# A change to a kernel

A Trainium2 kernel in raw Bass. Each change is traced through the code before it is run; then its result is given, and at the end why.

## The inputs

From the reference program:

~~~python
kernel_name = 'mk_metaformer_d1_conv_nhwc128_r4_08de2f'
~~~

The reference program's inputs, by name, type and shape:

~~~text
x: float32 [16, 56, 56, 32]
L0_conv_w_qkv: float32 [32, 96]
L0_conv_b_qkv: float32 [96]
L0_conv_w_proj: float32 [32, 32]
L0_conv_b_proj: float32 [32]
L0_conv_rel_table: float32 [169, 4]
L0_ffn_router_w: float32 [32, 8]
L0_ffn_router_b: float32 [8]
L0_ffn_expert_w: float32 [8, 32, 32]
L0_ffn_expert_b: float32 [8, 32]
~~~

## The kernel

This version passes the check below. Parts that the changes do not touch are left out, as marked.

~~~python
from contextlib import ExitStack
import numpy as np
import concourse.bass as bass
from concourse import mybir
F32 = mybir.dt.float32
F32R = mybir.dt.float32r
BF16 = mybir.dt.bfloat16
ALU = mybir.AluOpType
ACT = mybir.ActivationFunctionType
AX = mybir.AxisListType.X
IMAGES, SIDE, C = 16, 56, 32
WS, SHIFT, HEADS = 7, 3, 4
D = C // HEADS
SCALE = float(D) ** -0.5
N = WS * WS
E = 8
UNITS = 16
ROWS = 2 * SIDE
A = 4
Q = 16
TOK = A * WS
COLS = Q * N
HALF = COLS // 2
EVEN = N + 1
PAD = 64
SLOT = 32
HN = HEADS * N
GROUPS = 4
LN1_EPS, LN2_EPS = 1e-6, 1e-5
BELOW_ALL = -3.0e38
ROW_CUTS = ((0, 48), (48, 53), (53, 56))
COL_CUTS = ((0, 25), (25, 28))
TRANSFERS = 2 * len(ROW_CUTS) * len(COL_CUTS)
PRE_FILLS = 12
TOKEN_FILLS = 5
WEIGHT_FILLS = 19
AHEAD = 6
MIX_PRODUCTS = (5, 9, 13, 16)
SHIFT_STEP = 2
TOP2_STEPS = 22
PROBS_STEP = 15
GAP_STEP = 9
NORM1 = ("load", "norm1_center", "norm1_square", "norm1_scale")
PRE_ORDER = ("keep", "xt", "xt", "prepare", "qk", "qk", "qk", "qk", "place", "v", "v", "ob", "ob", "obt", "obt")
LATE = ("replicate", "wt", "mix", "mix_drain", "final", "store")
SIDE_TASKS = {
# ... lines 47 to 53 left out
    (8, 2): [("mix", 10), ("top2", 0)], (9, 0): [("mix", 11)], (9, 1): [("top2", 1)],
    (9, 2): [("mix", 12), ("mix_drain", 0)], (10, 0): [("top2", 2), ("mix", 13)], (10, 1): [("top2", 3), ("ob", 0)],
    (10, 2): [("mix", 14), ("top2_exp", 0)], (11, 0): [("mix", 15), ("top2", 4)], (11, 1): [("ob", 1), ("top2", 5)],
    (11, 2): [("mix", 16)], (12, 0): [("mix_drain", 1), ("top2", 6)], (12, 1): [("obt", 0), ("norm1_center", 0)],
    (12, 2): [("final", 0), ("top2", 7)], (13, 0): [("final", 1)], (13, 1): [("norm1_square", 0)],
    (13, 2): [("obt", 1), ("store", 0)], (14, 0): [("norm1_scale", 0)],
}
class Unit:
    def __init__(self, n, slab, par, number=None):
        self.n, self.slab, self.par = n, slab, par
        self.number = number
    def has_before(self, back):
        return self.number is None or self.number >= back
    def has_after(self):
        return self.number is None or self.number < UNITS - 1
    def after(self):
        return Unit(self.n + 1, None, None)
    def before(self, back):
        return Unit(self.n - back, None, None)
def fixed(n):
    return Unit(n, n // 2, n % 2, n)
def in_loop(it, offset):
    return Unit(it * 2 + offset, it + offset // 2, offset % 2)
def macro_step(older, post, att, ahead, next_unit):
    def side(place):
        for name, i in SIDE_TASKS.get(place, ()):
            unit = (next_unit if name in NORM1 else ahead if name in PRE_ORDER else
                    older if name in LATE else post)
            if unit is not None:
                yield name, unit, i
    for s in range(Q):
        yield "scores", att, s
        yield from side((s, 0))
        unit, q = (att, s + AHEAD) if s + AHEAD < Q else (ahead, s + AHEAD - Q)
        if unit is not None:
            yield "maximum", unit, q
            if q % 4 == 3:
                yield "split", unit, q // 4
        if s % 4 == 1:
            unit = att if s > 1 else post
            if unit is not None:
                yield "invert", unit, 2 * ((s // 4 - 1) % GROUPS) + 1
        yield from side((s, 1))
        yield "pv", att, s
        if s % 4 == SHIFT_STEP:
            g = (s // 4 + 1) % GROUPS
            if g or ahead is not None:
                yield "shift", att if g else ahead, g
        if s % 4 == 0:
            unit = att if s else post
            if unit is not None:
                yield "spread_sums", unit, (s // 4 - 1) % GROUPS
                yield "invert", unit, 2 * ((s // 4 - 1) % GROUPS)
        yield from side((s, 2))
        if s % 4 == 3:
            yield "pv_drain", att, s // 4
def program(eng):
    unit = [fixed(n) for n in range(UNITS)] + [None, None]
    for name in NORM1:
        yield name, unit[0], 0
    for k, name in enumerate(PRE_ORDER):
        yield name, unit[0], PRE_ORDER[:k].count(name)
        if name == "keep":
            yield "load", unit[1], 0
    for name in NORM1[1:]:
        yield name, unit[1], 0
    for q in range(AHEAD):
        yield "maximum", unit[0], q
        if q == 3:
            yield "split", unit[0], 0
    yield "shift", unit[0], 0
    yield from macro_step(None, None, *unit[0:3])
    yield from macro_step(None, *unit[0:4])
    yield from macro_step(*unit[0:5])
    yield from macro_step(*unit[1:6])
    with eng.Fori(0, (UNITS - 6) // 2) as it:
        near = [in_loop(it, 2 + k) for k in range(6)]
        yield from macro_step(*near[0:5])
        yield from macro_step(*near[1:6])
    yield from macro_step(*unit[UNITS - 4:UNITS + 1])
    yield from macro_step(*unit[UNITS - 3:UNITS + 2])
    tasks = [task for place in sorted(SIDE_TASKS) for task in SIDE_TASKS[place]]
    yield "spread_sums", unit[UNITS - 1], GROUPS - 1
    yield "invert", unit[UNITS - 1], 2 * GROUPS - 2
    yield "invert", unit[UNITS - 1], 2 * GROUPS - 1
    for name, i in tasks:
        if name not in NORM1 + PRE_ORDER:
            yield name, unit[UNITS - 2] if name in LATE else unit[UNITS - 1], i
    for name, i in tasks:
        if name in LATE:
            yield name, unit[UNITS - 1], i
def shape_constants():
    jj, ii = np.arange(N) // WS, np.arange(N) % WS
    late = lambda t: (t >= WS - SHIFT).astype(int)
    mask = np.zeros((128, 4, PAD), np.float32)
    for kind in range(4):
        for g in range(2):
            region = late(ii) * (kind & 1) + 2 * late(jj) * ((kind >> 1) & g)
            mask[PAD * g:PAD * g + N, kind, :N] = np.where(region[:, None] != region[None, :], -100.0, 0.0)
    shift_sel = np.zeros((128, 4, 2, 2, PAD), np.float32)
    for part in range(2):
        for q in range(4):
            for a in range(A):
                shift_sel[16 * part + 4 * q + a, q, a // 2, a % 2, :N] = 1.0
    weight_sel = np.zeros((96, 2, A, 4, C), np.float32)
    for part in range(3):
        for a in range(A):
            for e in range(E):
                weight_sel[32 * part + 8 * a + e, e // 4, a, e % 4, :] = 1.0
    first3 = np.zeros((128, 128), np.float32)
    first3[:3] = 1.0
    rank = np.tile(np.arange(E, 0, -1, dtype=np.float32), (128, 1))
    return {
        "ident": np.eye(128, dtype=np.float32), "mask": mask, "rank": rank,
        "identb": np.eye(128, dtype=np.float32), "first3": first3, "shift_sel": shift_sel,
        "weight_sel": weight_sel,
    }
CONST_COLS = {"ident": 128, "mask": 4 * PAD, "rank": E}
CONST_BF16_COLS = {"identb": 128, "first3": 128, "shift_sel": 4 * 2 * 128, "weight_sel": E * 128}
WEIGHT_COLS = {"wq": 128, "wk": 128, "biases": 4, "wv": 4 * C, "w_proj_o": 2 * C, "w_proj_b": 4 * 128,
               "wr": A * E, "rb": E, "bv_raw": C, "eb_raw": 128, "we": 2 * C}
def side_by_side(parts, cols):
    whole = np.zeros((128, sum(cols.values())), np.float32)
    c0 = 0
    for name, n in cols.items():
        flat = parts[name].reshape(parts[name].shape[0], n)
        whole[:flat.shape[0], c0:c0 + n] = flat
        c0 += n
    return whole
def laid_out_weights(w_qkv, b_qkv, w_proj, b_proj, router_w, router_b, expert_w, expert_b):
    zeros = lambda *shape: np.zeros(shape, np.float32)
    wq, wk = zeros(A, C, A, C), zeros(A, C, A, C)
# ... lines 186 to 212 left out
def metaformer_block(nc, x, weights, rel_table, consts, consts_bf16, out):
    with ExitStack() as ctx:
        def sb(name, shape, dt=F32):
            return ctx.enter_context(nc.sbuf_tensor(name, shape, dt))
        def bank(name):
            return ctx.enter_context(nc.psum_tensor(name, [128, 512], F32))
# ... lines 219 to 227 left out
        ident, identb, first3 = part["ident"], part["identb"], part["first3"]
# ... lines 229 to 232 left out
        wq, wk = part["wq"], part["wk"]
# ... lines 234 to 248 left out
        bv = sb("bv", [128, Q, C], BF16)
# ... lines 250 to 255 left out
        xt = sb("xt", [128, Q, WS, WS])
# ... lines 257 to 261 left out
        obt = [sb(f"obt{i}", [128, 2, 8, N]) for i in range(2)]
# ... lines 263 to 282 left out
        ps_max, ps_scores, ps_pv = bank("ps_max"), bank("ps_scores"), bank("ps_pv")
        ps_pre, ps_acc = bank("ps_pre"), bank("ps_acc")
        ps_token, ps_weight = bank("ps_token"), [bank(f"ps_weight{i}") for i in range(2)]
        per_unit = {
            "x_loaded": 16 * TRANSFERS, "x_kept_ready": 16, "out_stored": 16 * TRANSFERS,
            "sum1": 1, "mean1": 1, "centered1": 1, "squared1": 1, "sqsum1": 1, "var1": 1,
            "rstd1": 1, "normed1": 1,
            "sum2": 1, "mean2": 1, "centered2": 1, "squared2": 1, "sqsum2": 1, "var2": 1,
            "rstd2": 1, "normed2": 1,
# ... lines 292 to 302 left out
        def sem(name):
            return ctx.enter_context(nc.semaphore(name))
        x_loaded = sem("x_loaded")
# ... lines 306 to 323 left out
        pre_filled = sem("pre_filled")
        pre_drained = sem("pre_drained")
# ... lines 326 to 328 left out
        max_taken = sem("max_taken")
# ... lines 330 to 361 left out
        def upto(name, unit, i=None):
            k = per_unit[name]
            return unit.n * k + (k if i is None else i + 1)
        def over(s, n):
            return s.unsqueeze(2).to_broadcast([s.shape[0], s.shape[1], n])
        def pieces(dram, tile, unit):
            view = tile.rearrange("p j k c -> p (j k) c")
            for b in range(2):
                for r0, r1 in ROW_CUTS:
                    for c0, c1 in COL_CUTS:
                        h = (r0 + SHIFT) % SIDE
                        w = (TOK * unit.par + c0 + SHIFT) % SIDE
                        yield (view[SIDE * b + r0:SIDE * b + r1, c0:c1, :],
                               dram[unit.slab * 2 + b, h:h + r1 - r0, w:w + c1 - c0, :])
        def rel_loads():
            line = (2 * WS - 1) * HEADS
            for g in range(2):
                for mj in range(WS):
                    row = PAD * g + mj * WS
                    yield (rel_raw[row:row + WS, :, :, :].rearrange("p i j h -> p i (j h)"),
                           bass.AP(rel_table.tensor, rel_table.offset + mj * HEADS, [[line, WS], [line, WS], [1, WS * HEADS]]))
        rel_list = list(rel_loads())
        block = ctx.enter_context(nc.Block())
        @block.sync
        def _(sp):
            def load(v, _):
                if v.has_before(1):
                    sp.wait_ge(centered1, upto("centered1", v.before(1)))
                    sp.wait_ge(x_kept_ready, upto("x_kept_ready", v.before(1)))
                for tile, dram in pieces(x, xin, v):
                    sp.dma_start(tile, dram).then_inc(x_loaded, 16)
            def keep(v, _):
                sp.wait_ge(x_loaded, upto("x_loaded", v))
                if v.has_before(2):
                    sp.wait_ge(token_drained, upto("token_drained", v.before(2), 1))
                sp.dma_start(x_kept[v.par].rearrange("p j k c -> p (j k c)"),
                             xin.rearrange("p j k c -> p (j k c)")).then_inc(x_kept_ready, 16)
            def place(v, _):
                sp.wait_ge(pre_drained, upto("pre_drained", v, 5))
                if v.has_before(2):
                    sp.wait_ge(scores_filled, upto("scores_filled", v.before(2)))
                if v.number == 0:
                    sp.wait_ge(zeroed, 1)
                    sp.wait_ge(zeroed_even, 1)
                if v.number == 1:
                    sp.wait_ge(zeroed_odd, 1)
                for h in range(HEADS):
                    for a in range(A):
                        r = slice(C * a + D * h, C * a + D * h + D)
                        sp.dma_start(qbd[v.par][r, :, h, :], qp[r, :, :]).then_inc(q_placed, 16)
                for a in range(A):
                    r = slice(C * a, C * a + C)
                    sp.dma_start(kz[v.par][r, :, a, :], kp[r, :, :]).then_inc(k_placed, 16)
            def replicate(w, _):
                sp.wait_ge(token_drained, upto("token_drained", w, 3))
                if w.has_before(1):
                    sp.wait_ge(mixed, upto("mixed", w.before(1)))
                for a in range(A):
                    for e in range(4):
                        sp.dma_start(x4[C * e:C * e + C, a, :], x2t[C * a:C * a + C, :]).then_inc(x4_ready, 16)
            def store(w, _):
                sp.wait_ge(weight_drained, upto("weight_drained", w))
                for tile, dram in pieces(out, x2[w.par], w):
                    sp.dma_start(dram, tile).then_inc(out_stored, 16)
            for step, unit, i in program(sp):
                if step == "load":
                    load(unit, i)
                elif step == "keep":
                    keep(unit, i)
                elif step == "place":
                    place(unit, i)
                elif step == "replicate":
                    replicate(unit, i)
                elif step == "store":
                    store(unit, i)
            sp.wait_ge(out_stored, UNITS * per_unit["out_stored"])
        @block.gpsimd
        def _(pool):
            def norm1_center(v, _):
                pool.wait_ge(mean1, upto("mean1", v))
                if v.has_before(1):
                    pool.wait_ge(pre_filled, upto("pre_filled", v.before(1), 1))
                nc.gpsimd.tensor_tensor(
                    xc1[:, :, :, :], xin.rearrange("p j k c -> p k j c"),
                    st1[:, 1, :].rearrange("p (j k) -> p k j", j=A).unsqueeze(3).to_broadcast([ROWS, WS, A, C]),
                    ALU.add).then_inc(centered1, 1)
            def norm1_scale(v, _):
                pool.wait_ge(var1, upto("var1", v))
                nc.gpsimd.tensor_tensor(st1[:, 4, :], st1[:, 3, :], minus_half[:, :], ALU.pow).then_inc(rstd1, 1)
                pool.wait_ge(rstd1, upto("rstd1", v))
                pool.wait_ge(squared1, upto("squared1", v))
                xc = xc1[:, :, :, :].rearrange("p k j c -> p (k j) c")
                nc.gpsimd.tensor_tensor(xc, xc, over(st1[:, 4, :], C), ALU.mult).then_inc(normed1, 1)
            def norm2_center(w, _):
                pool.wait_ge(mean2, upto("mean2", w))
                if w.has_before(1):
                    pool.wait_ge(token_filled, upto("token_filled", w.before(1), 3))
                nc.gpsimd.tensor_tensor(
                    xc2[:, :, :, :], x2[w.par].rearrange("p j k c -> p k j c"),
                    st2[:, 1, :].rearrange("p (j k) -> p k j", j=A).unsqueeze(3).to_broadcast([ROWS, WS, A, C]),
                    ALU.add).then_inc(centered2, 1)
            def norm2_scale(w, _):
                pool.wait_ge(var2, upto("var2", w))
                nc.gpsimd.tensor_tensor(st2[:, 4, :], st2[:, 3, :], minus_half[:, :], ALU.pow).then_inc(rstd2, 1)
                pool.wait_ge(rstd2, upto("rstd2", w))
                pool.wait_ge(squared2, upto("squared2", w))
                xc = xc2[:, :, :, :].rearrange("p k j c -> p (k j) c")
                nc.gpsimd.tensor_tensor(xc, xc, over(st2[:, 4, :], C), ALU.mult).then_inc(normed2, 1)
            def invert(u, i):
                g, half = divmod(i, 2)
                quads = slice(2 * half, 2 * half + 2)
                pool.wait_ge(sums_inverted, upto("sums_inverted", u, i))
                pool.wait_ge(pv_drained, upto("pv_drained", u, g))
                if i == 0:
                    if u.has_before(1):
                        pool.wait_ge(projected, upto("projected", u.before(1), 1))
                nc.gpsimd.tensor_tensor(
                    on[:, :, 4 * g + 2 * half:4 * g + 2 * half + 2, :], oe[g % 2][:, quads, :, :].rearrange("p q s n -> p s q n"),
                    rz[g % 2][:, quads, :, :].rearrange("p q s n -> p s q n"), ALU.mult).then_inc(o_normed, 1)
            at = [0]
            def link(ins, w):
                ins.then_inc(top2_step, 1)
                pool.wait_ge(top2_step, upto("top2_step", w, at[0]))
                at[0] += 1
# ... lines 486 to 527 left out
        def _(act):
            def norm1_square(v, _):
                if v.has_before(3):
                    act.wait_ge(sqsum2, upto("sqsum2", v.before(3)))
                else:
                    if v.has_before(1):
                        act.wait_ge(sqsum1, upto("sqsum1", v.before(1)))
                act.wait_ge(centered1, upto("centered1", v))
                nc.scalar.activation(sq[:, :, :, :], xc1[:, :, :, :], ACT.Square).then_inc(squared1, 1)
            def norm2_square(w, _):
                if w.number is None or w.number + 2 < UNITS:
                    act.wait_ge(sqsum1, upto("sqsum1", Unit(w.n + 2, None, None)))
                else:
                    act.wait_ge(sqsum2, upto("sqsum2", w.before(1)))
                act.wait_ge(centered2, upto("centered2", w))
                nc.scalar.activation(sq[:, :, :, :], xc2[:, :, :, :], ACT.Square).then_inc(squared2, 1)
            def xt_drain(v, i):
                act.wait_ge(pre_filled, upto("pre_filled", v, i))
                k0, k1 = (0, 4) if i == 0 else (4, 7)
                if i == 0:
                    if v.has_before(1):
                        act.wait_ge(pre_filled, upto("pre_filled", v.before(1), 7))
                nc.scalar.copy(xt[:, :, k0:k1, :].rearrange("p q k i -> p k q i"),
                                    ps_pre[:, 0:(k1 - k0) * ROWS].rearrange("p (k q i) -> p k q i", q=Q, i=WS)).then_inc(pre_drained, 1)
            def qk_drain(v, i):
                act.wait_ge(pre_filled, upto("pre_filled", v, 2 + i))
                src = ps_pre[:, 0:HALF].rearrange("p (q n) -> p q n", n=N)
                if i < 2:
                    if v.has_before(1):
                        act.wait_ge(q_placed, upto("q_placed", v.before(1)))
                    ins = nc.scalar.activation(qp[:, 8 * i:8 * i + 8, :], src, ACT.Identity,
                                               bias=biases[:, 3:4], scale=SCALE)
                else:
                    if v.has_before(1):
                        act.wait_ge(k_placed, upto("k_placed", v.before(1)))
                    ins = nc.scalar.activation(kp[:, 8 * (i - 2):8 * (i - 2) + 8, 0:N], src, ACT.Identity,
                                               bias=biases[:, 1:2])
                ins.then_inc(pre_drained, 1)
            def v_drain(v, i):
                act.wait_ge(pre_filled, upto("pre_filled", v, 6 + i))
                if v.has_before(2):
                    act.wait_ge(pv_done, upto("pv_done", v.before(2)))
                if v.number == 1:
                    act.wait_ge(odd_v_zeroed, 2)
                for g in range(2):
                    r = slice(PAD * g, PAD * g + N)
                    ins = nc.scalar.copy(
                        vb[v.par][r, 8 * i:8 * i + 8, :, :, D * g:D * g + D].rearrange("p q s h d -> p (q s h) d"),
                        ps_pre[r, :].rearrange("p (t d) -> p t d", d=D))
                ins.then_inc(pre_drained, 1)
            def ob_drain(v, i):
                act.wait_ge(pre_filled, upto("pre_filled", v, 8 + i))
                if i == 0:
                    if v.has_before(1):
                        act.wait_ge(pre_filled, upto("pre_filled", v.before(1)))
                for p in range(2):
                    ins = nc.scalar.copy(obs[:, :, :, i, p, :].rearrange("p i b s -> p b i s"),
                                         ps_pre[:, 256 * p:256 * p + 256].rearrange("p (b i s) -> p b i s", b=2, s=16))
                ins.then_inc(pre_drained, 1)
            def obt_drain(v, i):
                act.wait_ge(pre_filled, upto("pre_filled", v, 10 + i))
                if i == 0:
                    if v.has_before(2):
                        act.wait_ge(projected, upto("projected", v.before(2), 1))
                nc.scalar.copy(
                    obt[v.par][:, :, 4 * i:4 * i + 4, :].rearrange("p s i n -> p i s n"),
                    ps_pre[:, :].rearrange("p (i s n) -> p i s n", s=2, n=PAD)[:, :, :, 0:N]).then_inc(pre_drained, 1)
            def shift_drain(u, g):
                act.wait_ge(shift_turned, upto("shift_turned", u, g))
                if g >= 2:
                    act.wait_ge(scores_filled, upto("scores_filled", u, 4 * (g - 2) + 3))
                else:
                    if u.has_before(1):
                        act.wait_ge(scores_filled, upto("scores_filled", u.before(1), 4 * (g + 2) + 3))
                if u.number == 0 and g == 1:
                    act.wait_ge(zeroed_odd, 1)
                nc.scalar.copy(mr[g % 2][0:32, :], ps_scores[0:32, 0:HN // 2].bitcast(BF16)).then_inc(shift_rows_ready, 1)
            def exponentials(u, q):
                act.wait_ge(scores_filled, upto("scores_filled", u, q))
                if q >= 2:
                    act.wait_ge(pv_done, upto("pv_done", u, q - 2))
                else:
                    if u.has_before(1):
                        act.wait_ge(pv_done, upto("pv_done", u.before(1), q + Q - 2))
                nc.scalar.activation(pt[q % 2][:, :, :, :].rearrange("p s h n -> p (s h n)"),
                                          ps_scores[:, 0:2 * HN], ACT.Exp).then_inc(probs_ready, 1)
            def pv_drain(u, g):
                act.wait_ge(pv_done, upto("pv_done", u, 4 * g + 3))
                if g >= 2:
                    act.wait_ge(o_normed, upto("o_normed", u, 2 * (g - 2) + 1))
                else:
                    if u.has_before(1):
                        act.wait_ge(o_normed, upto("o_normed", u.before(1), 2 * (g + 2) + 1))
                nc.scalar.copy(oe[g % 2][:, :, :, :].rearrange("p q s n -> p (q s n)"), ps_pv[:, 0:HALF]).then_inc(pv_drained, 1)
            def y_drain(w, b):
                act.wait_ge(projected, upto("projected", w, b))
                if b == 0:
                    if w.has_before(2):
                        act.wait_ge(weight_filled, upto("weight_filled", w.before(2)))
                    elif w.has_before(1):
                        act.wait_ge(token_filled, upto("token_filled", w.before(1), 1))
                nc.scalar.activation(
                    ym[:, :, SIDE * b:SIDE * b + SIDE].rearrange("p k (i j) -> p i k j", j=WS),
                    ps_acc[:, 0:HALF].rearrange("p (i k j) -> p i k j", k=WS, j=WS), ACT.Identity,
                    bias=biases[:, 2:3]).then_inc(y_drained, 1)
            def x2t_drain(w, i):
                act.wait_ge(token_filled, upto("token_filled", w, 2 + i))
                if i == 0:
                    if w.has_before(1):
                        act.wait_ge(x4_ready, upto("x4_ready", w.before(1)))
                c0, c1 = (0, 4 * ROWS) if i == 0 else (4 * ROWS, COLS)
                nc.scalar.copy(x2t[:, c0:c1], ps_token[:, 0:c1 - c0]).then_inc(token_drained, 1)
            def top2_exp(w, _):
                act.wait_ge(top2_step, upto("top2_step", w, GAP_STEP))
                nc.scalar.activation(top[:, 3, :], top[:, 2, :], ACT.Exp).then_inc(gap_exp, 1)
            def wt_drain(w, _):
                act.wait_ge(weight_filled, upto("weight_filled", w, 0))
                nc.scalar.copy(wt[:, :], ps_weight[0][0:96, 0:COLS // 2].bitcast(BF16)).then_inc(weight_drained, 1)
            def mix_drain(w, half):
                act.wait_ge(mixed, upto("mixed", w, 2 * half + 1))
                if half == 0:
                    if w.has_after():
                        act.wait_ge(token_filled, upto("token_filled", w.after(), 1))
                    else:
                        act.wait_ge(weight_filled, upto("weight_filled", w.before(1)))
                nc.scalar.copy(ym[:, :, :].rearrange("p k r -> p (k r)")[:, HALF * half:HALF * half + HALF],
                                    ps_acc[:, 0:HALF]).then_inc(sum_drained, 1)
            act.dma_start(const_tile[:, :], consts).then_inc(consts_loaded, 16)
            act.dma_start(weight_tile[:, :], weights).then_inc(weights_loaded, 16)
            act.dma_start(const_bf16_tile[:, :], consts_bf16).then_inc(weights_loaded, 16)
            act.wait_ge(rel_zeroed, 1)
            for dst, src in rel_list:
                act.dma_start(dst, src).then_inc(rel_loaded, 16)
            for step, unit, i in program(act):
                if step == "norm1_square":
                    norm1_square(unit, i)
                elif step == "norm2_square":
                    norm2_square(unit, i)
                elif step == "prepare" and unit.number == 0:
                    act.wait_ge(weights_ready, 1)
                elif step == "xt":
# ... lines 669 to 694 left out
        def _(dve):
            def norm1_center(v, _):
                dve.wait_ge(x_loaded, upto("x_loaded", v))
                if v.has_before(1):
                    dve.wait_ge(centered1, upto("centered1", v.before(1)))
                nc.vector.tensor_reduce(st1[:, 0, :], xin.rearrange("p j k c -> p (j k) c"), AX, ALU.add).then_inc(sum1, 1)
                dve.wait_ge(sum1, upto("sum1", v))
                nc.vector.tensor_scalar(st1[:, 1, :], st1[:, 0, :], -1.0 / C, None, ALU.mult).then_inc(mean1, 1)
            def norm1_scale(v, _):
                dve.wait_ge(squared1, upto("squared1", v))
                if v.has_before(1):
                    dve.wait_ge(normed1, upto("normed1", v.before(1)))
                nc.vector.tensor_reduce(st1[:, 2, :], sq[:, :, :, :].rearrange("p k j c -> p (k j) c"), AX, ALU.add).then_inc(sqsum1, 1)
                dve.wait_ge(sqsum1, upto("sqsum1", v))
                nc.vector.tensor_scalar(st1[:, 3, :], st1[:, 2, :], 1.0 / C, LN1_EPS, ALU.mult, ALU.add).then_inc(var1, 1)
            def norm2_center(w, _):
                dve.wait_ge(token_drained, upto("token_drained", w, 1))
                if w.has_before(1):
                    dve.wait_ge(centered2, upto("centered2", w.before(1)))
                nc.vector.tensor_reduce(st2[:, 0, :], x2[w.par].rearrange("p j k c -> p (j k) c"), AX, ALU.add).then_inc(sum2, 1)
                dve.wait_ge(sum2, upto("sum2", w))
                nc.vector.tensor_scalar(st2[:, 1, :], st2[:, 0, :], -1.0 / C, None, ALU.mult).then_inc(mean2, 1)
            def norm2_scale(w, _):
                dve.wait_ge(squared2, upto("squared2", w))
                if w.has_before(1):
                    dve.wait_ge(normed2, upto("normed2", w.before(1)))
                nc.vector.tensor_reduce(st2[:, 2, :], sq[:, :, :, :].rearrange("p k j c -> p (k j) c"), AX, ALU.add).then_inc(sqsum2, 1)
                dve.wait_ge(sqsum2, upto("sqsum2", w))
                nc.vector.tensor_scalar(st2[:, 3, :], st2[:, 2, :], 1.0 / C, LN2_EPS, ALU.mult, ALU.add).then_inc(var2, 1)
            def maximum(u, q):
                dve.wait_ge(max_filled, upto("max_filled", u, q))
                nc.vector.tensor_reduce(
                    mx[(q // 4) % 2][:, :, q % 4, :],
                    ps_max[0:2 * N, 0:2 * A * EVEN].rearrange("p (s a m) -> p s a m", s=2, a=A)[:, :, :, 0:N], AX, ALU.max).then_inc(max_taken, 1)
            def split(u, g):
                m = mx[g % 2].rearrange("p s q a -> p s (q a)")
                hi, lo = ms[g % 2][:, :, 0, :], ms[g % 2][:, :, 1, :]
                dve.wait_ge(max_taken, upto("max_taken", u, 4 * g + 3))
                if g >= 2:
                    dve.wait_ge(shift_turned, upto("shift_turned", u, g - 2))
                else:
                    if u.has_before(1):
                        dve.wait_ge(shift_turned, upto("shift_turned", u.before(1), g + 2))
                nc.vector.tensor_scalar(hi, m, -1.0, None, ALU.mult).then_inc(shift_rounded, 1)
                dve.wait_ge(shift_rounded, upto("shift_rounded", u, g))
                nc.vector.scalar_tensor_tensor(out=lo, in0=m, scalar=-1.0, in1=hi, op0=ALU.mult,
                                                    op1=ALU.subtract).then_inc(shift_split, 1)
            def spread_sums(u, g):
                dve.wait_ge(pv_drained, upto("pv_drained", u, g))
                if g >= 2:
                    dve.wait_ge(o_normed, upto("o_normed", u, 2 * (g - 2) + 1))
                else:
                    if u.has_before(1):
                        dve.wait_ge(o_normed, upto("o_normed", u.before(1), 2 * (g + 2) + 1))
                nc.vector.memset(waited[:, :], 0.0)
                nc.vector.stream_shuffle(rz[g % 2][:, :, :, :].rearrange("p q s n -> p (q s n)"),
                                         oe[g % 2][:, :, :, :].rearrange("p q s n -> p (q s n)"),
                                         [16 + k % 16 for k in range(SLOT)]).then_inc(sums_spread, 1)
            def invert(u, i):
                g, half = divmod(i, 2)
                dve.wait_ge(sums_spread, upto("sums_spread", u, g))
                sums = rz[g % 2][:, 2 * half:2 * half + 2, :, :].rearrange("p q s n -> p (q s n)")
                nc.vector.reciprocal(sums, sums).then_inc(sums_inverted, 1)
            def residual(w, i):
                dve.wait_ge(token_filled, upto("token_filled", w, i))
                dve.wait_ge(x_kept_ready, upto("x_kept_ready", w))
                k0, k1 = (0, 4) if i == 0 else (4, 7)
                if i == 0:
                    if w.has_before(2):
                        dve.wait_ge(out_stored, upto("out_stored", w.before(2)))
                nc.vector.tensor_tensor(
                    x2[w.par][:, :, k0:k1, :].rearrange("p j k c -> p k j c"),
                    ps_token[0:ROWS, 0:(k1 - k0) * 128].rearrange("p (k j c) -> p k j c", j=A, c=C),
                    x_kept[w.par][:, :, k0:k1, :].rearrange("p j k c -> p k j c"), ALU.add).then_inc(token_drained, 1)
            def router(w, _):
                dve.wait_ge(token_filled, upto("token_filled", w, 4))
                nc.vector.tensor_tensor(
                    logits[:, :, :], ps_token[0:ROWS, 0:TOK * E].rearrange("p (t e) -> p t e", e=E),
                    rb[:, :].unsqueeze(1).to_broadcast([ROWS, TOK, E]), ALU.add).then_inc(token_drained, 1)
            at = [0]
            def link(ins, w):
                ins.then_inc(top2_step, 1)
                dve.wait_ge(top2_step, upto("top2_step", w, at[0]))
                at[0] += 1
            def at_largest(w, vals, m):
                link(nc.vector.tensor_reduce(top[:, m, :], vals, AX, ALU.max), w)
                link(nc.vector.tensor_tensor(tmp[:, :, :], vals, over(top[:, m, :], E), ALU.is_equal), w)
                link(nc.vector.tensor_tensor(tmp[:, :, :], tmp[:, :, :],
                                             rank[:, :].unsqueeze(1).to_broadcast([ROWS, TOK, E]), ALU.mult), w)
            def first_of_them(w, r, pick):
                link(nc.vector.tensor_reduce(top[:, r, :], tmp[:, :, :], AX, ALU.max), w)
                link(nc.vector.tensor_tensor(pick, tmp[:, :, :], over(top[:, r, :], E), ALU.is_equal), w)
# ... lines 787 to 827 left out
            def final(w, i):
                dve.wait_ge(weight_filled, upto("weight_filled", w, 17 + i))
                k0, k1 = (0, 4) if i == 0 else (4, 7)
                tokens = x2[w.par][:, :, k0:k1, :].rearrange("p j k c -> p k j c")
                nc.vector.tensor_tensor(
                    tokens, ps_weight[(17 + i) % 2][0:ROWS, 0:(k1 - k0) * 128].rearrange("p (k j c) -> p k j c", j=A, c=C),
                    tokens, ALU.add).then_inc(weight_drained, 1)
            V = nc.vector
            def ones(buf):
                for g in range(2):
                    ins = V.memset(buf[PAD * g:PAD * g + N, :, :, :, 16 + D * g:16 + D * g + D].rearrange(
                        "p q s h t -> p (q s h) t"), 1.0)
                return ins
            count = [0]
            def chain(ins):
                ins.then_inc(weight_step, 1)
                count[0] += 1
                dve.wait_ge(weight_step, count[0])
            def prepare():
                dve.wait_ge(weights_loaded, 32)
                dve.wait_ge(consts_loaded, 16)
# ... lines 849 to 879 left out
            for step, unit, i in program(dve):
# ... lines 881 to 910 left out
                elif step == "final":
                    final(unit, i)
        @block.tensor
        def _(pe):
            mm = nc.tensor.matmul
            def xt_turn(v, i):
                if i or v.has_before(1):
                    pe.wait_ge(pre_drained, upto("pre_drained", v, i - 1))
                pe.wait_ge(normed1, upto("normed1", v))
                for k in range(*((0, 4) if i == 0 else (4, 7))):
                    ins = nc.tensor.transpose(ps_pre[:, (k % 4) * ROWS:(k % 4) * ROWS + ROWS],
                                              xc1[:, k, :, :].rearrange("p j c -> p (j c)"), ident[0:ROWS, 0:ROWS])
                ins.then_inc(pre_filled, 1)
            def qk(v, i):
                pe.wait_ge(pre_drained, upto("pre_drained", v, 1 + i))
                b = i % 2
                mm(ps_pre[:, 0:HALF], (wq if i < 2 else wk)[:, :],
                        xt[:, 8 * b:8 * b + 8, :, :].rearrange("p q k i -> p (q k i)"), start=True, stop=True).then_inc(pre_filled, 1)
            def v_products(v, i):
                pe.wait_ge(pre_drained, upto("pre_drained", v, 5 + i))
                mm(ps_pre[:, :], first3[:, :], bv[:, :, :].rearrange("p q c -> p (q c)"), start=True, stop=False,
                   skip_group_check=True)
                for q in range(8):
                    keys = xt[:, 8 * i + q, :, :].rearrange("p k i -> p (k i)")
                    for g in range(2):
                        ins = mm(ps_pre[PAD * g:PAD * g + N, 64 * q:64 * q + 64], keys,
                                 wv[:, g, :, :].rearrange("p s c -> p (s c)"), start=False,
                                 stop=(q == 7), skip_group_check=True)
                ins.then_inc(pre_filled, 1)
            def ob(v, i):
                pe.wait_ge(pre_drained, upto("pre_drained", v, 7 + i))
                for hh in range(2):
                    h = 2 * hh + i
                    for p in range(2):
                        for last_row in range(2):
                            kind = last_row + 2 * (v.par and p)
                            w0, w1 = (WS, WS + 1) if last_row else (0, WS)
                            dst = ps_pre[PAD * hh:PAD * hh + PAD, 256 * p:256 * p + 256].rearrange(
                                "p (b i s) -> p b i s", b=2, s=16)[:, :, w0:w1, :]
                            src = vb[v.par][:, :, p, h, 0:16].rearrange("p (b i) s -> p b i s", b=2)[:, :, w0:w1, :]
                            ins = mm(dst, bt[:, h, kind, :], src, start=True, stop=True)
                ins.then_inc(pre_filled, 1)
            def ob_turn(v, i):
                pe.wait_ge(pre_drained, upto("pre_drained", v, 9 + i))
                for k in range(4):
                    ins = nc.tensor.transpose(ps_pre[:, 128 * k:128 * k + 128],
                                              obs[:, 4 * i + k, :, :, :, :].rearrange("p b h s t -> p (b h s t)"),
                                              ident[:, :])
                ins.then_inc(pre_filled, 1)
            def max_scores(u, q):
                if q or u.has_before(1):
                    pe.wait_ge(max_taken, upto("max_taken", u, q - 1))
                if q == 0:
                    pe.wait_ge(q_placed, upto("q_placed", u))
                    pe.wait_ge(k_placed, upto("k_placed", u))
                for s in range(2):
                    ins = mm(ps_max[0:2 * N, A * EVEN * s:A * EVEN * s + A * EVEN],
                             qbd[u.par][:, q, 2 * s:2 * s + 2, :].rearrange("p h n -> p (h n)").bitcast(F32R),
                             kz[u.par][:, q, :, 0:EVEN].bitcast(F32R), start=True, stop=True)
                ins.then_inc(max_filled, 1)
            def shift_turn(u, g):
                pe.wait_ge(shift_split, upto("shift_split", u, g))
                for s in range(2):
                    ins = nc.tensor.transpose(
                        ps_scores[0:32, :].bitcast(BF16)[:, 2 * N * s:2 * N * s + 2 * N],
                        ms[g % 2][:, s, :, :].rearrange("p k r -> p (k r)"), identb[0:2 * N, 0:2 * N])
                ins.then_inc(shift_turned, 1)
# ... lines 978 to 1004 left out
            def y(w, b):
# ... lines 1006 to 1021 left out
                ins.then_inc(projected, 1)
            def turn_back(bank, i):
                for k in range(*((0, 4) if i == 0 else (4, 7))):
                    ins = nc.tensor.transpose(bank[0:ROWS, (k % 4) * 128:(k % 4) * 128 + 128], ym[:, k, :],
                                              ident[:, :])
                return ins
            def back(w, i):
                pe.wait_ge(y_drained, upto("y_drained", w))
                if i or w.has_before(1):
                    pe.wait_ge(token_drained, upto("token_drained", w, i - 1))
                turn_back(ps_token, i).then_inc(token_filled, 1)
            def x2t_turn(w, i):
                pe.wait_ge(token_drained, upto("token_drained", w, 1 + i))
                pe.wait_ge(normed2, upto("normed2", w))
                for k in range(*((0, 4) if i == 0 else (4, 7))):
                    ins = nc.tensor.transpose(ps_token[:, (k % 4) * ROWS:(k % 4) * ROWS + ROWS],
                                              xc2[:, k, :, :].rearrange("p j c -> p (j c)"), ident[0:ROWS, 0:ROWS])
                ins.then_inc(token_filled, 1)
            def router(w, _):
                pe.wait_ge(token_drained, upto("token_drained", w, 3))
                for k in range(WS):
                    ins = mm(ps_token[0:ROWS, 32 * k:32 * k + 32], x2t[:, ROWS * k:ROWS * k + ROWS],
                             wr[:, :, :].rearrange("p a e -> p (a e)"), start=True, stop=True)
                ins.then_inc(token_filled, 1)
            def wt_turn(w, _):
                if w.has_before(1):
                    pe.wait_ge(weight_drained, upto("weight_drained", w.before(1)))
                pe.wait_ge(top2_step, upto("top2_step", w))
                for k in range(WS):
                    ins = nc.tensor.transpose(ps_weight[0][0:96, :].bitcast(BF16)[:, ROWS * k:ROWS * k + ROWS],
                                              w_parts[:, k, :, :].rearrange("p t e -> p (t e)"),
                                              identb[0:ROWS, 0:ROWS])
                ins.then_inc(weight_filled, 1)
            def mix(w, i):
                if i < 16:
# ... lines 1057 to 1061 left out
                    mm(ps_weight[(1 + i) % 2][:, 0:HALF], weight_sel[:, eh, a, :], wt[:, HALF * half:HALF * half + HALF],
                            start=True, stop=True).then_inc(weight_filled, 1)
                if i not in MIX_PRODUCTS:
                    return
# ... lines 1066 to 1082 left out
            def final(w, i):
                pe.wait_ge(sum_drained, upto("sum_drained", w))
                pe.wait_ge(weight_drained, upto("weight_drained", w, 15 + i))
                turn_back(ps_weight[(17 + i) % 2], i).then_inc(weight_filled, 1)
# ... lines 1087 to 1122 left out
def kernel(x, L0_conv_w_qkv, L0_conv_b_qkv, L0_conv_w_proj, L0_conv_b_proj, L0_conv_rel_table,
# ... lines 1124 to 1138 left out
    args = [nc.dram_tensor(name, a.shape, mybir.dt.from_np(a.dtype), kind="ExternalInput").ap()
            for name, a in arrays.items()]
    args.append(nc.dram_tensor("out", (IMAGES, SIDE, SIDE, C), F32, kind="ExternalOutput").ap())
# ... lines 1142 to 1144 left out
~~~

## The check

Each version is built for the chip and then run in the instruction-level simulator with its race detector on. The run must end, and the outputs must be finite and agree with the reference within bounds. A version can fail by a data race, a semaphore race, a deadlock, NaN or inf, wrong values, a read of memory that it has not written, or a refusal by the build. The simulator fills memory that was never written with NaN and refuses most reads of bytes that still belong to an earlier tile. The race detector takes semaphore waits and drains, with what follows from them, as order. Queue order serves between TensorE's matmuls and transposes, except in the row-tile case below; on another engine it does not order a compute instruction's write after an earlier compute instruction's read, whatever the distance. It also counts as data races, when nothing orders them, two engines on one PSUM bank and 32-partition quadrant, reads included; two matmuls from different row tiles of one tiling mode into one bank and quadrant; and two Pool instructions in which different Q7 cores both read or both write the same 16 partitions, the cores being counted from each operand's start partition. A wait on an engine's compute instruction covers its earlier compute instructions. Most reads of SBUF or PSUM bytes last written under another tensor's name are refused, padding included.

## Change 1, to the kernel above

~~~diff
--- before.py
+++ after.py
@@ -58,6 +58,11 @@
     (12, 2): [("final", 0), ("top2", 7)], (13, 0): [("final", 1)], (13, 1): [("norm1_square", 0)],
     (13, 2): [("obt", 1), ("store", 0)], (14, 0): [("norm1_scale", 0)],
 }
+PROLOGUE = tuple((0, name) for name in NORM1 + ("keep",)) + ((1, "load"),) + tuple(
+    (0, name) for name in ("xt", "xt", "prepare", "qk", "qk", "qk", "qk", "place", "v", "v")) + (
+    (1, "norm1_center"), (0, "ob"), (0, "ob"), (1, "norm1_square"), (0, "obt"), (0, "obt"), (1, "norm1_scale")) + tuple(
+    (0, "maximum") for _ in range(AHEAD))
+TAIL = ((0, 8), (1, 2), (0, 2), (1, 2), (0, 3), (1, 1), (0, 3), (1, 1), (0, 3), (1, 1), (0, 5), (1, 12), (2, 24))
 class Unit:
     def __init__(self, n, slab, par, number=None):
         self.n, self.slab, self.par = n, slab, par
@@ -109,17 +114,12 @@
             yield "pv_drain", att, s // 4
 def program(eng):
     unit = [fixed(n) for n in range(UNITS)] + [None, None]
-    for name in NORM1:
-        yield name, unit[0], 0
-    for k, name in enumerate(PRE_ORDER):
-        yield name, unit[0], PRE_ORDER[:k].count(name)
-        if name == "keep":
-            yield "load", unit[1], 0
-    for name in NORM1[1:]:
-        yield name, unit[1], 0
-    for q in range(AHEAD):
-        yield "maximum", unit[0], q
-        if q == 3:
+    seen = []
+    for n, name in PROLOGUE:
+        k = seen.count((n, name))
+        seen.append((n, name))
+        yield name, unit[n], k
+        if name == "maximum" and k == 3:
             yield "split", unit[0], 0
     yield "shift", unit[0], 0
     yield from macro_step(None, None, *unit[0:3])
@@ -136,12 +136,14 @@
     yield "spread_sums", unit[UNITS - 1], GROUPS - 1
     yield "invert", unit[UNITS - 1], 2 * GROUPS - 2
     yield "invert", unit[UNITS - 1], 2 * GROUPS - 1
-    for name, i in tasks:
-        if name not in NORM1 + PRE_ORDER:
-            yield name, unit[UNITS - 2] if name in LATE else unit[UNITS - 1], i
-    for name, i in tasks:
-        if name in LATE:
-            yield name, unit[UNITS - 1], i
+    late = [task for task in tasks if task[0] in LATE]
+    rest = [task for task in tasks if task[0] not in NORM1 + PRE_ORDER + LATE]
+    chains = [[(name, unit[UNITS - 2], i) for name, i in late], [(name, unit[UNITS - 1], i) for name, i in rest],
+              [(name, unit[UNITS - 1], i) for name, i in late]]
+    for chain, count in TAIL:
+        for _ in range(count):
+            yield chains[chain].pop(0)
+    assert not any(chains)
 def shape_constants():
     jj, ii = np.arange(N) // WS, np.arange(N) % WS
     late = lambda t: (t >= WS - SHIFT).astype(int)
@@ -381,6 +383,13 @@
                     yield (rel_raw[row:row + WS, :, :, :].rearrange("p i j h -> p i (j h)"),
                            bass.AP(rel_table.tensor, rel_table.offset + mj * HEADS, [[line, WS], [line, WS], [1, WS * HEADS]]))
         rel_list = list(rel_loads())
+        def pre_bank(v, fill):
+            return ps_token if v.number == 0 and fill % 2 else ps_pre
+        def pre_free(v, fill):
+            operands = (-1, -1, 1, 1, 1, 1, 1, 1, 7, 7, 9, 9)[fill]
+            return max(operands, fill - 2) if v.number == 0 else fill - 1
+        def max_bank(u, q):
+            return ps_token if u.number == 0 and q < AHEAD and q % 2 else ps_max
         block = ctx.enter_context(nc.Block())
         @block.sync
         def _(sp):
@@ -548,10 +557,10 @@
                     if v.has_before(1):
                         act.wait_ge(pre_filled, upto("pre_filled", v.before(1), 7))
                 nc.scalar.copy(xt[:, :, k0:k1, :].rearrange("p q k i -> p k q i"),
-                                    ps_pre[:, 0:(k1 - k0) * ROWS].rearrange("p (k q i) -> p k q i", q=Q, i=WS)).then_inc(pre_drained, 1)
+                                    pre_bank(v, i)[:, 0:(k1 - k0) * ROWS].rearrange("p (k q i) -> p k q i", q=Q, i=WS)).then_inc(pre_drained, 1)
             def qk_drain(v, i):
                 act.wait_ge(pre_filled, upto("pre_filled", v, 2 + i))
-                src = ps_pre[:, 0:HALF].rearrange("p (q n) -> p q n", n=N)
+                src = pre_bank(v, 2 + i)[:, 0:HALF].rearrange("p (q n) -> p q n", n=N)
                 if i < 2:
                     if v.has_before(1):
                         act.wait_ge(q_placed, upto("q_placed", v.before(1)))
@@ -573,7 +582,7 @@
                     r = slice(PAD * g, PAD * g + N)
                     ins = nc.scalar.copy(
                         vb[v.par][r, 8 * i:8 * i + 8, :, :, D * g:D * g + D].rearrange("p q s h d -> p (q s h) d"),
-                        ps_pre[r, :].rearrange("p (t d) -> p t d", d=D))
+                        pre_bank(v, 6 + i)[r, :].rearrange("p (t d) -> p t d", d=D))
                 ins.then_inc(pre_drained, 1)
             def ob_drain(v, i):
                 act.wait_ge(pre_filled, upto("pre_filled", v, 8 + i))
@@ -582,7 +591,7 @@
                         act.wait_ge(pre_filled, upto("pre_filled", v.before(1)))
                 for p in range(2):
                     ins = nc.scalar.copy(obs[:, :, :, i, p, :].rearrange("p i b s -> p b i s"),
-                                         ps_pre[:, 256 * p:256 * p + 256].rearrange("p (b i s) -> p b i s", b=2, s=16))
+                                         pre_bank(v, 8 + i)[:, 256 * p:256 * p + 256].rearrange("p (b i s) -> p b i s", b=2, s=16))
                 ins.then_inc(pre_drained, 1)
             def obt_drain(v, i):
                 act.wait_ge(pre_filled, upto("pre_filled", v, 10 + i))
@@ -591,7 +600,7 @@
                         act.wait_ge(projected, upto("projected", v.before(2), 1))
                 nc.scalar.copy(
                     obt[v.par][:, :, 4 * i:4 * i + 4, :].rearrange("p s i n -> p i s n"),
-                    ps_pre[:, :].rearrange("p (i s n) -> p i s n", s=2, n=PAD)[:, :, :, 0:N]).then_inc(pre_drained, 1)
+                    pre_bank(v, 10 + i)[:, :].rearrange("p (i s n) -> p i s n", s=2, n=PAD)[:, :, :, 0:N]).then_inc(pre_drained, 1)
             def shift_drain(u, g):
                 act.wait_ge(shift_turned, upto("shift_turned", u, g))
                 if g >= 2:
@@ -656,6 +665,7 @@
             act.dma_start(weight_tile[:, :], weights).then_inc(weights_loaded, 16)
             act.dma_start(const_bf16_tile[:, :], consts_bf16).then_inc(weights_loaded, 16)
             act.wait_ge(rel_zeroed, 1)
+            act.wait_ge(x_loaded, per_unit["x_loaded"])
             for dst, src in rel_list:
                 act.dma_start(dst, src).then_inc(rel_loaded, 16)
             for step, unit, i in program(act):
@@ -725,7 +735,7 @@
                 dve.wait_ge(max_filled, upto("max_filled", u, q))
                 nc.vector.tensor_reduce(
                     mx[(q // 4) % 2][:, :, q % 4, :],
-                    ps_max[0:2 * N, 0:2 * A * EVEN].rearrange("p (s a m) -> p s a m", s=2, a=A)[:, :, :, 0:N], AX, ALU.max).then_inc(max_taken, 1)
+                    max_bank(u, q)[0:2 * N, 0:2 * A * EVEN].rearrange("p (s a m) -> p s a m", s=2, a=A)[:, :, :, 0:N], AX, ALU.max).then_inc(max_taken, 1)
             def split(u, g):
                 m = mx[g % 2].rearrange("p s q a -> p s (q a)")
                 hi, lo = ms[g % 2][:, :, 0, :], ms[g % 2][:, :, 1, :]
@@ -914,57 +924,61 @@
         def _(pe):
             mm = nc.tensor.matmul
             def xt_turn(v, i):
-                if i or v.has_before(1):
+                if v.has_before(1):
                     pe.wait_ge(pre_drained, upto("pre_drained", v, i - 1))
                 pe.wait_ge(normed1, upto("normed1", v))
                 for k in range(*((0, 4) if i == 0 else (4, 7))):
-                    ins = nc.tensor.transpose(ps_pre[:, (k % 4) * ROWS:(k % 4) * ROWS + ROWS],
+                    ins = nc.tensor.transpose(pre_bank(v, i)[:, (k % 4) * ROWS:(k % 4) * ROWS + ROWS],
                                               xc1[:, k, :, :].rearrange("p j c -> p (j c)"), ident[0:ROWS, 0:ROWS])
                 ins.then_inc(pre_filled, 1)
             def qk(v, i):
-                pe.wait_ge(pre_drained, upto("pre_drained", v, 1 + i))
+                pe.wait_ge(pre_drained, upto("pre_drained", v, pre_free(v, 2 + i)))
                 b = i % 2
-                mm(ps_pre[:, 0:HALF], (wq if i < 2 else wk)[:, :],
+                mm(pre_bank(v, 2 + i)[:, 0:HALF], (wq if i < 2 else wk)[:, :],
                         xt[:, 8 * b:8 * b + 8, :, :].rearrange("p q k i -> p (q k i)"), start=True, stop=True).then_inc(pre_filled, 1)
             def v_products(v, i):
-                pe.wait_ge(pre_drained, upto("pre_drained", v, 5 + i))
-                mm(ps_pre[:, :], first3[:, :], bv[:, :, :].rearrange("p q c -> p (q c)"), start=True, stop=False,
+                pe.wait_ge(pre_drained, upto("pre_drained", v, pre_free(v, 6 + i)))
+                bank = pre_bank(v, 6 + i)
+                mm(bank[:, :], first3[:, :], bv[:, :, :].rearrange("p q c -> p (q c)"), start=True, stop=False,
                    skip_group_check=True)
                 for q in range(8):
                     keys = xt[:, 8 * i + q, :, :].rearrange("p k i -> p (k i)")
                     for g in range(2):
-                        ins = mm(ps_pre[PAD * g:PAD * g + N, 64 * q:64 * q + 64], keys,
+                        ins = mm(bank[PAD * g:PAD * g + N, 64 * q:64 * q + 64], keys,
                                  wv[:, g, :, :].rearrange("p s c -> p (s c)"), start=False,
                                  stop=(q == 7), skip_group_check=True)
                 ins.then_inc(pre_filled, 1)
             def ob(v, i):
-                pe.wait_ge(pre_drained, upto("pre_drained", v, 7 + i))
+                pe.wait_ge(pre_drained, upto("pre_drained", v, pre_free(v, 8 + i)))
                 for hh in range(2):
                     h = 2 * hh + i
                     for p in range(2):
                         for last_row in range(2):
                             kind = last_row + 2 * (v.par and p)
                             w0, w1 = (WS, WS + 1) if last_row else (0, WS)
-                            dst = ps_pre[PAD * hh:PAD * hh + PAD, 256 * p:256 * p + 256].rearrange(
+                            dst = pre_bank(v, 8 + i)[PAD * hh:PAD * hh + PAD, 256 * p:256 * p + 256].rearrange(
                                 "p (b i s) -> p b i s", b=2, s=16)[:, :, w0:w1, :]
                             src = vb[v.par][:, :, p, h, 0:16].rearrange("p (b i) s -> p b i s", b=2)[:, :, w0:w1, :]
                             ins = mm(dst, bt[:, h, kind, :], src, start=True, stop=True)
                 ins.then_inc(pre_filled, 1)
             def ob_turn(v, i):
-                pe.wait_ge(pre_drained, upto("pre_drained", v, 9 + i))
+                pe.wait_ge(pre_drained, upto("pre_drained", v, pre_free(v, 10 + i)))
                 for k in range(4):
-                    ins = nc.tensor.transpose(ps_pre[:, 128 * k:128 * k + 128],
+                    ins = nc.tensor.transpose(pre_bank(v, 10 + i)[:, 128 * k:128 * k + 128],
                                               obs[:, 4 * i + k, :, :, :, :].rearrange("p b h s t -> p (b h s t)"),
                                               ident[:, :])
                 ins.then_inc(pre_filled, 1)
             def max_scores(u, q):
-                if q or u.has_before(1):
+                if u.number == 0 and q < AHEAD:
+                    if q >= 2:
+                        pe.wait_ge(max_taken, upto("max_taken", u, q - 2))
+                else:
                     pe.wait_ge(max_taken, upto("max_taken", u, q - 1))
                 if q == 0:
                     pe.wait_ge(q_placed, upto("q_placed", u))
                     pe.wait_ge(k_placed, upto("k_placed", u))
                 for s in range(2):
-                    ins = mm(ps_max[0:2 * N, A * EVEN * s:A * EVEN * s + A * EVEN],
+                    ins = mm(max_bank(u, q)[0:2 * N, A * EVEN * s:A * EVEN * s + A * EVEN],
                              qbd[u.par][:, q, 2 * s:2 * s + 2, :].rearrange("p h n -> p (h n)").bitcast(F32R),
                              kz[u.par][:, q, :, 0:EVEN].bitcast(F32R), start=True, stop=True)
                 ins.then_inc(max_filled, 1)
~~~

### Trace

1. Hunks in order.
   - Constants: `PROLOGUE` and `TAIL` are new tables.
   - `program`: the prologue order now comes from `PROLOGUE`. Unit 1's `norm1_center`, `norm1_square` and `norm1_scale` move between unit 0's v, ob and obt steps. The tail interleaves two chains and takes a third whole after them.
   - Helpers: `pre_bank` and `max_bank` choose `ps_token` for unit 0's odd fills and odd early maxima. `pre_free` gives the `pre_drained` index to wait for.
   - ACT: the drains read `pre_bank(...)`, and one `x_loaded` wait is added before the rel loads.
   - DVE: `maximum` reads `max_bank`.
   - PE: `xt_turn`, `qk`, `v_products`, `ob`, `ob_turn` and `max_scores` write the chosen bank with altered waits.

2. Does the prologue keep its indices? `seen.count((n, name))` gives xt 0,1; qk 0..3; v, ob and obt 0,1; maximum 0..5, with `split` after k == 3. Unit 1 has each name once, so k is 0. The set of steps is unchanged.

3. Can the moved unit 1 steps lock up?
   - Pool's `norm1_center` for unit 1 waits `mean1` >= 2 and `pre_filled` >= 2. PE raises `pre_filled` to 2 with xt 1, well before ob.
   - DVE's `mean1` needs unit 1's load, which waits `centered1` >= 1 and `x_kept_ready` >= 16. Both come from unit 0 steps.
   - ACT's `norm1_square` for unit 1 waits `sqsum1` >= 1 and `centered1` >= 2, and neither needs a later ACT step.
   - None of these waits points forward in the printed code.

4. Is the added ACT wait `act.wait_ge(x_loaded, per_unit["x_loaded"])` ambiguous? The value is 16*12 = 192. Unit 1's transfers are issued only after `x_kept_ready` >= 16, and `keep` itself waits `x_loaded` >= 192. The 192 can therefore be met only by unit 0's transfers. SP issues that load without needing ACT, so no cycle forms.

5. Do the unit 0 fills respect two banks? Even fills use `ps_pre` and odd fills use `ps_token`.
   - Fill 0 has no predecessor. Fill 1 goes to the other bank with no wait, so dropping `if i` costs nothing here.
   - Fill 2: pre_free = max(1, 0) = 1, so `pre_drained` >= 2. Both halves of xt are present and `ps_pre` is free.
   - Fill 3: max(1, 1) = 1, so fill 1 of `ps_token` is drained.
   - Fills 4 to 7 give 2, 3, 4, 5, each the previous user of the same bank.
   - Fill 8: max(7, 6) = 7, so both v halves of `vb` are ready. Fill 9: 7.
   - Fill 10: max(9, 8) = 9, so both halves of `obs` are ready. Fill 11: max(9, 9) = 9, giving `pre_drained` >= 10.
   - While ACT drains one bank, PE fills the other. The Trainium skill's PSUM page treats bank and quadrant as the unit of conflict, so these fills stay apart.

6. Other units: `pre_free` returns fill - 1, which gives 1+i, 5+i, 7+i and 9+i as before. In `xt_turn`, `has_before(1)` holds for every unit except number 0, so the wait stays. Unit 1's first xt waits `pre_drained` >= 12.

7. Are the drain operands consistent? `xt_drain` uses fill i, qk 2+i, v 6+i, ob 8+i and obt 10+i, on both PE and ACT. `ob_turn` writes 512 fp32 columns, exactly one bank.

8. Who last used `ps_token` before the maxima? Fill 11, `ob_turn(0, 1)`, writes all 512 columns on 128 partitions. ACT's `obt_drain(0, 1)` then waits `pre_filled` >= 12, reads `pre_bank(v, 11)` = `ps_token` and raises `pre_drained` to 12. The next PE steps after obt 1 are maximum 0 and then maximum 1, because `norm1_scale` has no printed PE handler.

9. Trace of those maxima:
   - q = 0 takes `if u.number == 0 and q < AHEAD`; `if q >= 2` is false. It waits `q_placed` and `k_placed` and writes `ps_max`.
   - q = 1 takes the same branch, again with no `max_taken` wait. `max_bank` gives `ps_token`, and the two matmuls write partitions 0 to 97, columns 0 to 399.
   - Question: does anything here follow `obt_drain(0, 1)`?

10. Candidates for that order:
    - PE's last `pre_drained` wait is fill 11's, at value 10, which covers only drains 0 to 9.
    - `q_placed` and `k_placed` come from SP's `place`, which waits `pre_drained` index 5, value 6, plus the zeroing semaphores. That is earlier than drain 11.
    - The `max_taken` waits start at q = 2 and cover DVE's reads only.
    - PE queue order places q = 1 after its own fill 11 but says nothing of ACT's read.
    - The dispatch lines of PE are left out, but the diff does not alter them.
    No printed wait closes it. PE's write at q = 1 is unordered with ACT's read of the same bytes, bank and quadrants. On the chip the PSUM page calls such an overlap a `PSUM_COLLISION`.

11. Is q = 0 also exposed? It writes `ps_max`, which no fill uses. q = 2 waits `max_taken` 1 and q = 3 waits 2, each freeing its bank. q = 6 waits `max_taken` >= 6. Only the first maximum in `ps_token` lacks its wait.

12. Tail counts: chain 0 takes 8+2+3+3+3+5 = 24, chain 1 takes 2+2+1+1+1+12 = 19 and chain 2 takes 24. The late tasks are replicate, wt, 17 mixes, 2 mix_drains, 2 finals and store = 24. The 19 fits y 2, back 2, norm2 3, x2t 2, router 1, top2 8 and top2_exp 1. The early `SIDE_TASKS` rows and the bodies of `y` and `mix` are left out, so whether `ps_acc` is shared safely in the new tail cannot be settled here.

13. Weighing: the missing order between `obt_drain(0, 1)` and `max_scores(0, 1)` occurs in the prologue, on every schedule, before any tail question arises. The race detector orders by waits, so it should report the `ps_token` pair even if the timing is lucky. The forecast is a data race on `ps_token`.

Verdict before the run: it fails with a data race (chance of passing: 5 in 100).

### Result

The version failed with a data race.

~~~text
PsumBankConflict: PSUM bank conflict (core 0): PE WRITE(ps_token) and the earlier Activation READ(ps_token) both use PSUM bank 5, partitions 0-31, and nothing orders them: the earlier instruction is Activation instruction #35 and engine PE is only synchronized with Activation instructions through #32.
Prior Instruction I-1563 : ACT TensorCopy wait:S[pre_filled]>=12 out=[dt.float32@obt0_set+196:[[784, 128], [49, 4], [392, 2], [1, 49]]] in=[dt.float32@ps_token_set:[[512, 128], [64, 8], [1, 49]]]  update:S[pre_drained]++1
Current Instruction I-4888 :  PE Matmult out=[dt.float32@ps_token_set:[[512, 98], [1, 200]]] in=[dt.float32r@kz0_set+256:[[4096, 128], [64, 4], [1, 50]], dt.float32r@qbd0_set+196:[[3136, 128], [1, 98]]] start_tensor_calc=True stop_tensor_calc=True tile_size=(128, 128) tile_position=(0, 0) 
~~~

## Trying a fix

Steps 8 to 10 found it: PE's `max_scores(0, 1)` writes `ps_token` (bank 5) unordered with ACT #35, `obt_drain(0, 1)`, while PE is synchronized only through #32. A wait for `pre_drained` 12 at q = 1 is needed; q = 0 uses `ps_max`.

~~~diff
--- before.py
+++ after.py
@@ -971,4 +971,6 @@
             def max_scores(u, q):
                 if u.number == 0 and q < AHEAD:
+                    if q == 1:
+                        pe.wait_ge(pre_drained, upto("pre_drained", u))
                     if q >= 2:
                         pe.wait_ge(max_taken, upto("max_taken", u, q - 2))
~~~

The new wait asks for `pre_drained` 12, which `obt_drain(0, 1)` itself raises after its read. That drain needs only fills already issued, so no cycle forms; unit 1's first drain follows a fill that PE issues later, so the count is exact. Writes to `ps_token` after the early maxima follow the q = 6 wait for six maxima. The main risk is the new tail, where `y` of unit 15 may share `ps_acc` with unit 14's mixes in left-out lines. Chance of passing: 83 in 100.

The patched version deadlocked.

~~~text
DeadlockException: Deadlock detected!
simulate(): machine quiescent with 44 timeline(s) still parked — deadlock:
  core 0 I-1486: parked on SemWait { wait: SyncWait { sync_type: semaphore, id: 112, ant_name: Some("mean2"), wait_mode: sem_ge_imm, wait_value: Some(16), wait_reg: None }, receive_overhead_ns: 8 }
  core 0 I-2846: parked on SemWait { wait: SyncWait { sync_type: semaphore, id: 136, ant_name: Some("projected"), wait_mode: sem_ge_imm, wait_value: Some(31), wait_reg: None }, receive_overhead_ns: 4 }
  core 0 I-4674: parked on SemWait { wait: SyncWait { sync_type: semaphore, id: 141, ant_name: Some("weight_filled"), wait_mode: sem_ge_imm, wait_value: Some(274), wait_reg: None }, receive_overhead_ns: 7 }
  core 0 I-4676: parked on DeviceAcquire { device: Engine { engine: DVE, component: WAIT_STAGE }, role: OTHER, parts: DeviceParts { mask: 65535, mode: 0 } }
[cut]
~~~

### A second try, on top of the first

The `ps_token` race is gone; a fault that it hid shows. With 19 fills a unit, `weight_filled` 274 = 14*19 + 8 is unit 14's `mix` 6; the previous value, 273, is `mix` 5's. `projected` 31 = 15*2 + 1 is `y(15, 0)`, and `mean2` 16 is unit 15's. The message is cut and does not name PE's wait. In `TAIL`, `(0, 8)` takes `replicate`, `wt` and mixes 0 to 5 before `(1, 2)` takes both `y` steps. 5 is in `MIX_PRODUCTS`. Its left-out product likely waits for unit 15's `y_drained`, because `ps_acc` serves both; `y_drain(15, 0)` waits for `projected` 31, and PE issues that `y` only later. The repair must put both `y` steps before `mix` 5: 7 late tasks first, then 3. The later order and the 24 remain.

~~~diff
--- before.py
+++ after.py
@@ -63,5 +63,5 @@
     (1, "norm1_center"), (0, "ob"), (0, "ob"), (1, "norm1_square"), (0, "obt"), (0, "obt"), (1, "norm1_scale")) + tuple(
     (0, "maximum") for _ in range(AHEAD))
-TAIL = ((0, 8), (1, 2), (0, 2), (1, 2), (0, 3), (1, 1), (0, 3), (1, 1), (0, 3), (1, 1), (0, 5), (1, 12), (2, 24))
+TAIL = ((0, 7), (1, 2), (0, 3), (1, 2), (0, 3), (1, 1), (0, 3), (1, 1), (0, 3), (1, 1), (0, 5), (1, 12), (2, 24))
 class Unit:
     def __init__(self, n, slab, par, number=None):
~~~

Both `y` steps and their drains now precede `mix` 5 on every engine, so its product can find `ps_acc` drained. The `back` steps still precede `mix_drain(14, 0)`, which waits for them. Chain 0 totals 7+3+2*0+3+3+3+5 = 24, so the final assert holds. The risk is a left-out wait that orders `y` against another late step, or a later cycle in the tail; the printed waits show none. Chance of passing: 82 in 100.

The patched version passed the check.

The run confirms both repairs together; it was not made on a chip. The q = 1 wait adds only the missing order: the first patch's run went past that pair. The `TAIL` patch moves one `mix` step of unit 14 behind the `y` steps of unit 15, so the interleaving stays and neither bank sharing nor overlap is withdrawn as a whole. That `mix` 5 waits for `y_drained`, and which tasks the first 8 are, was guessed at left-out lines; the pass agrees but shows no such line.

## Why change 1 failed

The rule that decides the first fault is in the check: a PE write and an ACT read of one PSUM bank and quadrant need an order made by waits, and PE's own queue order gives none against ACT. The PSUM page says the same of the chip, where an overlap raises `PSUM_COLLISION` and can corrupt the read. Nothing in the failing version keeps the two apart there, so a chip is exposed too (not run). Before change 1 these maxima went to `ps_max`, which no fill or ACT drain used.

The second fault is in the order of `TAIL`. An engine runs its steps in program order, so a wait can be met only by steps that do not themselves depend on a later step of the same engine. With the first 8 late tasks ahead of both `y` steps, the tail stopped; with 7 ahead of them, and the eighth behind, it ran to its end. The likely closing edge is a wait in the left-out product of `mix` 5 for `ps_acc` to be drained of `y`. Before the change the tail took the tasks in the sorted order of `SIDE_TASKS`, the order inside `macro_step`, which kept these steps clear of such a cycle.

The trace in hindsight. Steps 9 and 10 decided the first fault: no wait for q = 1, and fill 11's value 10 covering drains 0 to 9. Step 8 correctly identified fill 11 as the earlier writer and `obt_drain(0, 1)` as the reader.

Recounted and holding: `pre_free` for fills 2 to 11, 98 partitions and 400 columns, 192 for `x_loaded`, and tail chains of 24, 19 and 24. One remark is false and had no effect on the verdict: step 1 has all three unit 1 norm steps move between unit 0's v, ob and obt steps, but `norm1_scale` still comes after both obt steps, as before.

Step 8's remark on PE handlers and step 10's on dispatch rest on left-out lines; the first message's PE matmul after fill 11's drain agrees with them. Step 12 left the tail open, asking only whether `ps_acc` is shared safely. The runs settle more: with the race mended, the tail's order deadlocked, a fault that right totals per chain do not exclude, and the patched version's order passed.

To carry over. When a second PSUM bank is lent to a sequence of fills and then to a following sequence, check that waits order the first write of the new sequence in each bank after the last drain of the old one there, which the last fill's own wait may not reach. When chains of steps are interleaved by counts, check the order at each boundary against the waits, since right totals do not exclude a deadlock.
